# Adaptive-norm transformer block: masked attention, then feed-forward with ternary weights

A Trainium2 kernel in raw Bass, and a series of changes to it. Each change is traced through the code, then its result is given.

The kernel runs an attention phase and then a feed-forward phase, each as one program per engine that walks the batches in a software pipeline: a few unrolled iterations, a `Fori` loop over pairs of batches, and an unrolled tail. In the attention phase four slots of ten units interleave scores, exponentials, value products and projections, and two PSUM banks named `misc` are shared by many small uses whose order `misc_uses_before` counts. In the feed-forward phase four token tiles per batch pass through two normalisations, a ternary product with Gelu, a third normalisation and a second ternary product. Buffers such as `x1`, `base` and `gate` are double-buffered by batch parity. Semaphores that count uses or batches are what orders the engines and the DMAs.

## The inputs

The reference program's inputs, by name, type and shape:

~~~text
L0_attn_x: float32 [32, 512, 256]
L0_attn_Wqkv: float32 [256, 768]
L0_attn_Wout: float32 [256, 256]
L0_ffn_ln1_g: float32 [256]
L0_ffn_ln1_b: float32 [256]
L0_ffn_w1: float32 [1024, 256]
L0_ffn_b1: float32 [1024]
L0_ffn_ln2_g: float32 [1024]
L0_ffn_ln2_b: float32 [1024]
L0_ffn_w2: float32 [256, 1024]
L0_ffn_b2: float32 [256]
L0_c: float32 [32, 256]
L0_wmod: float32 [256, 1536]
~~~

## The kernel

This version passes the check below. Parts that the changes do not touch are left out, as marked.

~~~python
import numpy as np
import concourse.bass as bass
from concourse import mybir
from contextlib import ExitStack
F32 = mybir.dt.float32
F32R = mybir.dt.float32r
BF16 = mybir.dt.bfloat16
ALU = mybir.AluOpType
ACT = mybir.ActivationFunctionType
AX = mybir.AxisListType
P = 128
T = 512
NT = T // P
C = 256
KC = C // P
HEADS = 16
HD = C // HEADS
HG = 4
GROUPS = HEADS // HG
PAIRS = HEADS // 2
UNITS = 10
HID = 1024
KH = HID // P
EPS = 1e-5
MASKED = -1e30
MODS = 6 * C
M_ROW = 63
MISC_USES = (4, 6, 6, 4)
MISC_BEFORE = (0, 2, 5, 8)
MISC_PER_BATCH = 10
def wait(eng, sem, count):
    if isinstance(count, int) and count <= 0:
        return
    eng.wait_ge(sem, count)
def wait_apart(eng, sem, count, passed):
    wait(eng, sem, count)
    eng.sem_inc(passed, 1)
def misc_uses_before(b, slot, order):
    return (b + 1) * MISC_PER_BATCH + MISC_BEFORE[slot] + order // 2
def head_of(group, half, side):
    return HG * group + 2 * half + side
def attention_phase(nc, io, keep, ctx):
    def sb(name, shape, dt=F32):
        return ctx.enter_context(nc.sbuf_tensor(name, shape, dt))
    def pb(name):
        return ctx.enter_context(nc.psum_tensor(name, [P, 512], F32))
    def sem(name):
        return ctx.enter_context(nc.semaphore(name))
    NB = io["x"].shape[0]
# ... lines 50 to 112 left out
    FIRST, LAST = 4, NB - 2
    def there(n):
        return not isinstance(n, int) or 0 <= n < NB
    def iterations(eng, body, start):
        for b in range(start, FIRST):
            body(b, b // 2, b % 2)
        with eng.Fori(0, (LAST - FIRST) // 2) as i:
            for par in range(2):
                body(i * 2 + (FIRST + par), i + FIRST // 2, par)
        for b in range(LAST, NB + 2):
            body(b, b // 2, b % 2)
# ... lines 124 to 137 left out
    def h_t(q, k):
        return x[q][:, :, P * k:P * k + P]
    def tiles_of(a):
        return a[:, :].rearrange("p (t j) -> p t j", j=P)
    def w_qkv_in(k):
        return probs[k][:, PAIRS:UNITS, :].rearrange("p u n -> p (u n)")[:, 0:3 * C]
    EXACT = ((-1, 2), (-1, 3), (0, 0), (0, 1))
    VALUE = ((-1, 1), (-1, 2), (-1, 3), (0, 0))
    MAXT = ((-1, 3), (0, 0), (0, 1), (0, 2))
# ... lines 147 to 152 left out
    with nc.Block() as block:
        @block.sync
        def _(sp):
# ... lines 156 to 169 left out
            sp.dma_start(w_out[:, :, :], io["w_out"].rearrange("(k p) n -> p k n", p=P)).then_inc(w_out_in, 16)
            def body(b, hb, par):
                if isinstance(b, int) and b == -1:
                    additive_rows(sp, 0)
# ... lines 174 to 181 left out
                if there(n):
# ... lines 183 to 185 left out
                    wait(sp, gated_ok, KC * (n - 1))
                    sp.dma_start(gate[q][:, :], mod_rows[n, 2 * C:3 * C].partition_broadcast(P)).then_inc(gate_in[q], 16)
                n = b + 1
                if there(n):
# ... lines 190 to 201 left out
                if there(n):
                    for bank in range(2):
                        sp.wait_ge(misc_ok[bank], misc_uses_before(b, 2, 4 + bank) + 1)
                    sp.dma_start(x1_d[n], res[par][:, :, :]).then_inc(x1_out[par], 16)
            iterations(sp, body, -2)
            for i in range(2):
                sp.wait_ge(x1_out[i], 16 * (NB // 2))
        @block.gpsimd
        def _(pool):
            pool.memset(half_pow[:, :], -0.5)
            for i in range(2):
                ins = pool.memset(v_ones[i][:, :, :, :], 1.0)
            ins.then_inc(ones_ok, 1)
            def body(b, hb, par):
                if isinstance(b, int) and b == 0:
                    pool.wait_ge(rows_ok, 1)
                    pool.dma_start(mod_rows, rows).then_inc(setup_out, 16)
                    for i in range(4):
                        pool.wait_ge(tern_ok, i + 1)
                        pool.dma_start(io["tern"][:, 1024 * i:1024 * i + 1024],
                                     rounded[i % 2].bitcast(F32)).then_inc(tern_out[i % 2], 16)
                n = b - 2
                if there(n):
                    wait(pool, gate_in[par], 16 * hb)
                    wait(pool, wo_ps, 2 * n)
                    if isinstance(n, int) and n == 0:
                        pool.wait_ge(w_out_in, 16)
                    for k in range(KC):
                        wait(pool, gated_ok, KC * n + k)
                        pool.tensor_tensor(w_gated[:, :], w_out[:, k, :], gate[par][:, :], ALU.mult).then_inc(product_ok, 1)
                        pool.tensor_tensor(w_gated_hi[:, k, :], w_out[:, k, :], gate[par][:, :], ALU.mult).then_inc(ghi_ok, 1)
                        pool.wait_ge(product_ok, KC * n + k + 1)
                        pool.wait_ge(ghi_ok, KC * n + k + 1)
                        pool.tensor_tensor(w_gated_lo[:, k, :], w_gated[:, :], w_gated_hi[:, k, :].bitcast(F32),
                                           ALU.subtract).then_inc(gated_ok, 1)
                for s in range(4):
                    m, mg = MAXT[s]
                    if there(b + m):
                        pool.wait_ge(misc_ok[0], misc_uses_before(b, s, 0) + 1)
                        wait_apart(pool, ex_ps, GROUPS * UNITS * (b + m - 1), passed[0])
                        for half in range(2):
                            pool.dma_start(q_st[(par + m) % 2][M_ROW:P:64, 2 * mg + half, :].bitcast(F32),
                                           neg_max[mg % 2][8 * half:8 * half + 8, :].bitcast(F32)).then_inc(max_in[mg % 2], 16)
                    if s == 0 and there(b + 1):
                        for k in range(KC):
                            pool.wait_ge(hhi_ok, KC * (b + 1) + k + 1)
                            wait(pool, v_ps, 2 * (b + 1))
                            pool.tensor_tensor(tiles_of(h_lo[k]), h_t((par + 1) % 2, k), tiles_of(h_hi[k]).bitcast(F32),
                                               ALU.subtract).then_inc(hlo_ok, 1)
                    if s == 1 and isinstance(b, int) and b == -1:
                        additive_rows(pool, 1)
                    if s == 3 and there(b + 2):
                        pool.wait_ge(aggr_ok, b + 3)
                        wait_apart(pool, xhat_ok, b + 2, passed[0])
                        pool.tensor_scalar(var_eps[:, :], mean_var[:, :, 1], EPS, None, ALU.add).then_inc(var_ok, 1)
                        pool.wait_ge(var_ok, b + 3)
                        pool.tensor_tensor(rstd[:, :], var_eps[:, :], half_pow[:, :], ALU.pow).then_inc(rstd_ok, 1)
            iterations(pool, body, -2)
        @block.scalar
        def _(act):
            act.wait_ge(c_in, 16)
            act.activation(e_t, c_t, ACT.Exp, scale=-1.0).then_inc(exp_c_ok, 1)
            def body(b, hb, par):
                prep = there(b + 1)
                first = isinstance(b, int) and b == -1
                for s in range(4):
                    if first and s == 0:
# ... lines 269 to 273 left out
                    if first and s == 1:
                        act.wait_ge(raw_in, 16 * 4)
                        act.wait_ge(const_ok, 1)
                        for i in range(4):
                            wait(act, abs_ok, i)
                            act.activation(under, raw[i], ACT.Abs, accum_out=part[:, i:i + 1]).then_inc(abs_ok, 1)
                    if isinstance(b, int) and b == 0 and s == 2:
                        act.wait_ge(setup_out, 16)
                        act.wait_ge(tern_ok, 4)
                    e, g = EXACT[s]
                    n = b + e
                    v, vg = VALUE[s]
                    for u in range(UNITS):
                        if there(n):
                            act.wait_ge(ex_ps, GROUPS * UNITS * n + UNITS * g + u + 1)
                            if u == 0:
                                wait(act, pv_ps, GROUPS * n + g - 1)
                            act.activation(probs[g % 2][:, u, :], ex_bank[u % 2][:, :], ACT.Exp).then_inc(exp_ok, 1)
                        if (s, u) in ((0, 6), (1, 0)) and prep:
                            k = s
                            act.wait_ge(xt_ps, KC * (b + 1) + k + 1)
                            act.activation(h_t((par + 1) % 2, k), tiles_of(misc[k]), ACT.Identity,
                                           bias=mod_cols[:, k, bass.ds(b + 1, 1)],
                                           scale=mod_cols[:, 2 + k, bass.ds(b + 1, 1)]).then_inc(misc_ok[k], 1)
                        if s in (1, 2) and u in (4, 6) and prep:
                            which = "q_hi" if u == 4 else "k_hi"
                            use = 4 * (b + 1) + 2 * (s - 1) + (u - 4) // 2
                            act.wait_ge(qk_ps, use + 1)
                            if u == 4:
                                wait(act, stacked[s - 1], 24 * 16 * (b + 1))
                            act.activation(dense[which][:, s - 1, :], misc[(u - 4) // 2][:, :], ACT.Copy).then_inc(hi_ok, 1)
                        if s == 1 and u >= 8 and there(b - 2):
# ... lines 306 to 308 left out
                            act.activation(attn_hi[k], misc[k][:, :], ACT.Copy).then_inc(athi_ok, 1)
                        if s == 3 and u in (5, 7) and prep:
                            j = (u - 5) // 2
                            act.wait_ge(v_ps, 2 * (b + 1) + j + 1)
                            wait(act, pv_ps, GROUPS * b)
                            if isinstance(b, int) and b < 1:
                                act.wait_ge(ones_ok, 1)
                                wait(act, sum_ok, b + 1)
# ... lines 317 to 328 left out
        def _(dve):
            links = 0
            def link(ins):
                nonlocal links
                links += 1
                ins.then_inc(chain, 1)
                dve.wait_ge(chain, links)
            dve.wait_ge(exp_c_ok, 1)
            link(dve.tensor_scalar_add(d_t, e_t, 1.0))
            link(dve.reciprocal(e_t, d_t))
            dve.tensor_tensor(silu, c_t, e_t, ALU.mult).then_inc(silu_ok, 1)
            def constants():
                dve.wait_ge(mod_ok, 1)
                dve.tensor_copy(mod_cols[:, 0:2, :], col_ps[:, 0:2, :])
                dve.tensor_scalar_add(mod_cols[:, 2:4, :], col_ps[:, 2:4, :], 1.0).then_inc(mod_cols_ok, 1)
                dve.wait_ge(ident_in, 16)
                dve.wait_ge(const_in, 16 * 5)
                for k in range(KC):
                    dve.tensor_scalar(w_qkv_hi[:, k, 0:C], w_qkv_in(k)[:, 0:C], HD ** -0.5, None, ALU.mult)
                    dve.tensor_copy(w_qkv_hi[:, k, C:3 * C], w_qkv_in(k)[:, C:3 * C]).then_inc(dve_const, 1)
                    dve.wait_ge(dve_const, k + 1)
                    dve.scalar_tensor_tensor(out=w_qkv_lo[:, k, 0:C], in0=w_qkv_in(k)[:, 0:C], scalar=HD ** -0.5,
                                             in1=w_qkv_hi[:, k, 0:C].bitcast(F32), op0=ALU.mult, op1=ALU.subtract)
                    dve.tensor_tensor(w_qkv_lo[:, k, C:3 * C], w_qkv_in(k)[:, C:3 * C],
                                      w_qkv_hi[:, k, C:3 * C].bitcast(F32), ALU.subtract)
                for a, b_ in zip(rounded, (over, under)):
                    dve.tensor_copy(a, b_)
                dve.tensor_copy(masks[:, :, :], mask_in)
                dve.tensor_copy(ident_b[:, :], ident[:, :]).then_inc(const_ok, 1)
# ... lines 358 to 395 left out
            def statistics(n, half, q, t):
                if t == 0:
                    dve.wait_ge(x_in[q], 16 * (half + 1))
                    wait(dve, xhat_ok, n)
                    wait(dve, aggr_ok, n)
                ins = dve.bn_stats(stats[:, t, :], x[q][:, t, :])
                if t == NT - 1:
                    ins.then_inc(stats_ok, 1)
            def mean_and_variance(n):
                wait_apart(dve, stats_ok, n + 1, passed[1])
                for t in range(NT):
                    ins = dve.bn_aggr(mean_var[:, t, :], stats[:, t, :])
                ins.then_inc(aggr_ok, 1)
            def body(b, hb, par):
# ... lines 410 to 413 left out
                for s in range(4):
                    m, mg = MAXT[s]
                    for u in range(UNITS):
                        if s == 0 and u < NT and prep:
                            normalise_x(b + 1, (par + 1) % 2, u)
                            if isinstance(b, int) and b == -1 and u == NT - 1:
                                constants()
                        if there(b):
# ... lines 422 to 434 left out
                        if u == 2 and there(b + m):
# ... lines 436 to 438 left out
                            dve.tensor_scalar(neg_max[mg % 2][:, :], misc[0][0:16, 0:P], -1.0, None,
                                              ALU.mult).then_inc(misc_ok[0], 1)
                        if u == (4 if s == 0 else 3) and there(b - 1):
                            n_ot = GROUPS * (b - 1) + s
                            dve.wait_ge(ot_ps, n_ot + 1)
                            wait(dve, misc_ok[1], misc_uses_before(b - 1, 3, 1) + 1 if s == 0 else misc_uses_before(b, s - 1, 1) + 1)
                            ot = misc[1][:, :].rearrange("p (a c) -> p a c", c=32)
                            dve.reciprocal(recip[:, :], ot[:, :, HD]).then_inc(recip_ok, 1)
                            dve.wait_ge(recip_ok, n_ot + 1)
                            wait(dve, at_ps, 2 * (b - 2))
                            dve.tensor_tensor(
                                attn[(par + 1) % 2][:, :, 64 * s:64 * s + 64].rearrange("p i (h d) -> p i h d", d=HD),
                                ot[:, :, 0:HD].rearrange("p (i h) d -> p i h d", h=HG),
                                recip[:, :].rearrange("p (i h) -> p i h", h=HG).unsqueeze(3).to_broadcast([P, NT, HG, HD]),
                                ALU.mult).then_inc(misc_ok[1], 1)
                        if (s, u) in ((0, 7), (1, 1)) and prep:
                            k = s
                            dve.wait_ge(misc_ok[k], misc_uses_before(b, 0, 2 + k) + 1)
                            wait(dve, v_ps, 2 * (b + 1))
                            dve.tensor_copy(tiles_of(h_hi[k]), h_t((par + 1) % 2, k)).then_inc(hhi_ok, 1)
                        if (s, u) in ((1, 9), (2, 0)) and there(b - 2):
                            k = s - 1
                            dve.wait_ge(athi_ok, KC * (b - 2) + k + 1)
                            dve.tensor_tensor(attn_lo[k], misc[k][:, :], attn_hi[k].bitcast(F32),
                                              ALU.subtract).then_inc(misc_ok[k], 1)
                        if s in (1, 2) and u in (5, 7) and prep:
                            hi, lo = ("q_hi", "q_lo") if u == 5 else ("k_hi", "k_lo")
                            use = 4 * (b + 1) + 2 * (s - 1) + (u - 5) // 2
# ... lines 467 to 470 left out
                        if s == 3 and u < 2 and there(b - 2):
                            n, j = b - 2, u
                            dve.wait_ge(wo_ps, 2 * n + j + 1)
                            wait(dve, res_in[par], 16 * hb)
                            dve.tensor_tensor(res[par][:, 2 * j:2 * j + 2, :], res[par][:, 2 * j:2 * j + 2, :],
                                              misc[j][:, :].rearrange("p (t c) -> p t c", t=2), ALU.add).then_inc(misc_ok[j], 1)
                        if s == 3 and 2 <= u < 2 + NT and there(b + 2):
                            statistics(b + 2, hb + 1, par, u - 2)
                        if s == 3 and u == 7 and there(b + 2):
                            mean_and_variance(b + 2)
            iterations(dve, body, -2)
        @block.tensor
        def _(pe):
# ... lines 484 to 496 left out
            def misc_free(b, s, order):
                wait(pe, misc_ok[order % 2], misc_uses_before(b, s, order))
                return misc[order % 2]
            def misc_skip(b, s, order):
                wait(pe, misc_ok[order % 2], misc_uses_before(b, s, order))
                pe.sem_inc(misc_ok[order % 2], 1)
            def product(out, hi, lo, w_hi, w_lo, k):
                pe.matmul(out, lo, w_hi, start=(k == 0), stop=False)
                pe.matmul(out, hi, w_lo, start=False, stop=False)
                return pe.matmul(out, hi, w_hi, start=False, stop=(k == KC - 1))
            def steps(u):
                return 2 if u // 2 in (1, 3) else 1
# ... lines 509 to 576 left out
            def body(b, hb, par):
                prep = there(b + 1)
                for s in range(4):
# ... lines 580 to 582 left out
                    if isinstance(b, int) and b == -1 and s == 1:
                        pe.wait_ge(const_ok, 1)
                    if isinstance(b, int) and b == -1 and s == 3:
                        pe.wait_ge(ones_ok, 1)
                        pe.wait_ge(abs_ok, 4)
                        pe.matmul(sum_ps, ones, part[:, :], start=True, stop=True).then_inc(sum_ok, 1)
                    if isinstance(b, int) and b == 0 and s == 0:
                        pe.wait_ge(rows_in_ok, 1)
                        pe.wait_ge(sum_read, 1)
                    for u in range(UNITS):
# ... lines 593 to 611 left out
                        if u == (3 if s == 0 else 2):
                            if there(b - 1):
                                bank = misc_free(b, s, 1)
                                pe.wait_ge(osum_ok, GROUPS * (b - 1) + s + 1)
                                for i in range(NT):
                                    ins = pe.transpose(bank[:, P * i:P * i + P], o_sum[s % 2][:, P * i:P * i + P], ident[:, :])
                                ins.then_inc(ot_ps, 1)
                            else:
                                misc_skip(b, s, 1)
                        if s == 0 and u in (5, 9):
                            k = (u - 5) // 4
                            if prep:
                                bank = misc_free(b, s, 2 + k)
                                pe.wait_ge(xhat_ok, b + 2)
                                for t in range(NT):
                                    ins = pe.transpose(bank[:, P * t:P * t + P], x[(par + 1) % 2][:, t, P * k:P * k + P], ident[:, :])
                                ins.then_inc(xt_ps, 1)
                            else:
                                misc_skip(b, s, 2 + k)
                        if s in (1, 2) and u in (3, 5):
                            j = (u - 3) // 2
                            if prep:
                                bank = misc_free(b, s, 2 + j)
                                pe.wait_ge(hlo_ok, KC * (b + 2))
                                col = C * j + P * (s - 1)
                                for k in range(KC):
                                    pe.matmul(bank[:, :], w_qkv_lo[:, k, col:col + P], h_hi[k][:, :], start=(k == 0), stop=False)
                                    pe.matmul(bank[:, :], w_qkv_hi[:, k, col:col + P], h_lo[k][:, :], start=False, stop=False)
                                    ins = pe.matmul(bank[:, :], w_qkv_hi[:, k, col:col + P], h_hi[k][:, :],
                                                    start=False, stop=(k == KC - 1))
                                ins.then_inc(qk_ps, 1)
                            else:
                                misc_skip(b, s, 2 + j)
                        if s == 1 and u in (8, 9):
                            k = u - 8
                            if there(b - 2):
                                bank = misc_free(b, s, 4 + k)
                                pe.wait_ge(misc_ok[1], misc_uses_before(b - 1, 3, 1) + 1)
                                for t in range(NT):
                                    ins = pe.transpose(bank[:, P * t:P * t + P], attn[par][:, t, P * k:P * k + P], ident[:, :])
                                ins.then_inc(at_ps, 1)
                            else:
                                misc_skip(b, s, 4 + k)
                        if s == 2 and u in (7, 9):
                            j = (u - 7) // 2
                            if there(b - 2):
                                bank = misc_free(b, s, 4 + j)
                                for i in range(KC):
                                    pe.wait_ge(misc_ok[i], misc_uses_before(b, 1, 4 + i) + 1)
                                pe.wait_ge(gated_ok, KC * (b - 1))
                                for t in range(2):
                                    for k in range(KC):
                                        tok = P * (2 * j + t)
                                        ins = product(bank[:, C * t:C * t + C], attn_hi[k][:, tok:tok + P], attn_lo[k][:, tok:tok + P],
# ... lines 666 to 669 left out
                        if s == 3 and u in (4, 6):
                            j = (u - 4) // 2
                            if prep:
                                bank = misc_free(b, s, 2 + j)
                                for t in range(2):
                                    for k in range(KC):
                                        tok = P * (2 * j + t)
                                        ins = product(bank[:, C * t:C * t + C], h_hi[k][:, tok:tok + P], h_lo[k][:, tok:tok + P],
                                                      w_qkv_hi[:, k, 2 * C:3 * C], w_qkv_lo[:, k, 2 * C:3 * C], k)
                                ins.then_inc(v_ps, 1)
# ... lines 680 to 682 left out
def ffn_phase(nc, io, keep, ctx):
    def sb(name, shape, dt=F32):
        return ctx.enter_context(nc.sbuf_tensor(name, shape, dt))
    def pb(name, n):
        return ctx.enter_context(nc.psum_tensor(name, [P, n], F32))
    def sem(name):
        return ctx.enter_context(nc.semaphore(name))
    NB = io["x"].shape[0]
# ... lines 691 to 751 left out
    FIRST, LAST = 4, NB - 2
    def there(n):
        return not isinstance(n, int) or 0 <= n < NB
    def iterations(eng, body):
        for b in range(-2, FIRST):
            body(b, b // 2, b % 2)
        with eng.Fori(0, (LAST - FIRST) // 2) as i:
            for par in range(2):
                body(i * 2 + (FIRST + par), i + FIRST // 2, par)
        for b in range(LAST, NB + 1):
            body(b, b // 2, b % 2)
    def previous(b, t):
        return (b, t - 1) if t else (b - 1, NT - 1)
    def back(b, t, steps):
        for _ in range(steps):
            b, t = previous(b, t)
        return b, t
    def tile_of(b, t):
        return NT * b + t
    with nc.Block() as block:
        @block.sync
        def _(sp):
            def constants():
                for a, n in ((ln1_g, "ln1_g"), (ln1_b, "ln1_b"), (ln2_b, "ln2_b")):
                    sp.dma_start(a[:, :], io[n]).then_inc(const_in, 16)
                sp.dma_start(b1_two[:, :], io["b1"].partition_broadcast(2)).then_inc(const_in, 16)
                sp.dma_start(g2[:, :], io["ln2_g"].partition_broadcast(P)).then_inc(const_in, 16)
                sp.dma_start(b2_all[:, :], io["b2"].partition_broadcast(P)).then_inc(const_in, 16)
                sp.dma_start(tern1[:, :].bitcast(F32), io["tern"][:, 0:KC * HID]).then_inc(tern_in, 16)
                sp.dma_start(tern2[:, :].bitcast(F32), io["tern"][:, KC * HID:]).then_inc(tern_in, 16)
            def body(b, hb, par):
                odd = 1 - par
                if there(b + 2):
                    wait(sp, xh_ok, b + 1)
                    sp.dma_start(x1[par][:, :, :], x1_d[b + 2]).then_inc(x1_in[par], 16)
                    wait(sp, h0_ok, b + 1)
                    sp.dma_start(shift_scale[par][:, :, :],
                                 mod_rows[b + 2, 3 * C:5 * C].rearrange("(a c) -> a c", a=2).partition_broadcast(P)).then_inc(ss_in[par], 16)
                if there(b):
                    wait(sp, out_left[par], 16 * hb)
                    sp.dma_start(base[par][:, :, :], x1_d[b]).then_inc(base_in[par], 16)
                if isinstance(b, int) and b == -2:
                    constants()
                if there(b + 1):
                    wait(sp, y_ok, NT * b)
                    sp.dma_start(gate[odd][:, :], mod_rows[b + 1, 5 * C:6 * C].partition_broadcast(P)).then_inc(gate_in[odd], 16)
                if there(b - 1):
                    sp.wait_ge(out_ok, NT * b)
                    sp.dma_start(out_d[b - 1], base[odd][:, :, :]).then_inc(out_left[odd], 16)
            iterations(sp, body)
            for i in range(2):
                sp.wait_ge(out_left[i], 16 * (NB // 2))
        @block.gpsimd
        def _(pool):
            pool.memset(half_pow[:, :], -0.5).then_inc(pow_ok, 1)
            pool.wait_ge(pow_ok, 1)
            def rstd(i, n):
                pool.wait_ge(ag_ok[i], n + 1)
                wait_apart(pool, (xh_ok, h1_ok)[i], n, passed[0])
                pool.tensor_scalar(ve[i][:, :], mv[i][:, :, 1], EPS, None, ALU.add).then_inc(ve_ok[i], 1)
                pool.wait_ge(ve_ok[i], n + 1)
                pool.tensor_tensor(rs[i][:, :], ve[i][:, :], half_pow[:, :], ALU.pow).then_inc(rs_ok[i], 1)
            def body(b, hb, par):
                odd = 1 - par
                n = b + 1
                for t in range(NT):
                    mb, mt = previous(b, t)
                    if there(mb):
                        tile = tile_of(mb, mt)
                        pool.wait_ge(usq_ok, tile + 1)
                        wait_apart(pool, y_ok, tile - 3, passed[0])
                        pool.tensor_scalar(uve[mt % 2][:, :], usq[mt % 2][:, :], 1.0 / HID, EPS, ALU.mult, ALU.add).then_inc(uve_ok, 1)
                        pool.wait_ge(uve_ok, tile + 1)
                        pool.tensor_tensor(urs[mt][:, :], uve[mt % 2][:, :], half_pow[:, 0:1], ALU.pow).then_inc(urs_ok, 1)
                    if there(b - 1):
                        pool.wait_ge(y_ok, tile_of(b - 1, t) + 1)
                        pool.tensor_tensor(base[odd][:, t, :], base[odd][:, t, :], y[t % 2][:, :], ALU.add).then_inc(out_ok, 1)
                    if there(n) and t == 0:
                        rstd(1, n)
                    if there(n) and t >= 2:
                        j = t - 2
                        pool.wait_ge(hhi_ok, 2 * n + j + 1)
                        wait(pool, up_ok, NT * (n - 1))
                        pool.tensor_tensor(h_lo[odd][:, :, 2 * P * j:2 * P * j + 2 * P], hf[j][:, :, :],
                                           h_hi[odd][:, :, 2 * P * j:2 * P * j + 2 * P].bitcast(F32),
                                           ALU.subtract).then_inc(hlo_ok, 1)
                    if there(b + 2) and t == 1:
                        rstd(0, b + 2)
                    if there(b + 2) and t == 2:
                        pool.wait_ge(xh_ok, b + 3)
                        pool.wait_ge(ss_in[par], 16 * (hb + 2))
                        wait(pool, h1_ok, b + 2)
                        ss = shift_scale[par]
                        pool.tensor_tensor(h0[:, :, :], xh[:, :, :], ss[:, 1, :].unsqueeze(1).to_broadcast([P, NT, C]),
                                           ALU.mult).then_inc(scaled_ok, 1)
                        pool.wait_ge(scaled_ok, b + 3)
                        pool.tensor_tensor(h0[:, :, :], h0[:, :, :], ss[:, 0, :].unsqueeze(1).to_broadcast([P, NT, C]),
                                           ALU.add).then_inc(h0_ok, 1)
                    if there(b) and t == 3:
                        pool.wait_ge(gate_in[par], 16 * (hb + 1))
                        wait(pool, base_ok, b)
                        if isinstance(b, int) and b == 0:
                            pool.wait_ge(row_ok, 1)
                        pool.tensor_tensor(gated_const[:, :], gate[par][:, :], const_row[:, :], ALU.mult).then_inc(gc_ok, 1)
                        pool.wait_ge(gc_ok, b + 1)
                        pool.wait_ge(base_in[par], 16 * (hb + 1))
                        pool.tensor_tensor(base[par][:, :, :], base[par][:, :, :],
                                           gated_const[:, :].unsqueeze(1).to_broadcast([P, NT, C]), ALU.add).then_inc(base_ok, 1)
            iterations(pool, body)
        @block.scalar
        def _(act):
            def gain_and_shift(n, j):
                if isinstance(n, int) and n == 0:
                    act.wait_ge(const_in, 16 * 6)
                act.wait_ge(xt_ok, 2 * n + j + 1)
                wait(act, hlo_ok, 2 * (n - 1) + j + 1)
                for k in range(KC):
                    ins = act.activation(hf[j][:, k, :].rearrange("p (t c) -> p t c", t=2),
                                         xt_ps[:, :].rearrange("p (t k c) -> p k t c", t=2, k=KC)[:, k],
                                         ACT.Identity, bias=ln1_b[:, k:k + 1], scale=ln1_g[:, k:k + 1])
                ins.then_inc(hf_ok, 1)
            def body(b, hb, par):
                odd = 1 - par
                n = b + 1
                for t in range(NT):
                    bb, bt = back(b, t, 2)
                    if there(bb):
                        tile = tile_of(bb, bt)
                        act.wait_ge(ut_ok, tile + 1)
                        wait(act, down_ok, tile - 1)
                        act.activation(u_hi[bt % 2][:, :], ut_ps[:, :], ACT.Copy).then_inc(uhi_ok, 1)
                    if t >= 2 and there(n):
                        gain_and_shift(n, t - 2)
                    mb, mt = previous(b, t)
                    if there(mb):
                        tile = tile_of(mb, mt)
                        act.wait_ge(mean_ok, tile + 1)
                        wait(act, uve_ok, tile - 1)
                        wait(act, usq_ok, tile)
                        act.activation(squares[:, :], u_act[mt % 2][:, :], ACT.Square, bias=minus_mean[mt % 2][:, 0:1],
                                       accum_out=usq[mt % 2][:, 0:1]).then_inc(usq_ok, 1)
                    if there(b):
                        tile = tile_of(b, t)
                        act.wait_ge(up_ok, tile + 1)
                        wait(act, uc_ok, tile - 1)
                        act.activation(u_act[t % 2][:, :], up_ps[t % 2][:, :], ACT.Gelu,
                                       scale=inv_scale[:, 0:1], accum_out=usum[t % 2][:, 0:1]).then_inc(gelu_ok, 1)
            iterations(act, body)
        @block.vector
        def _(dve):
# ... lines 902 to 907 left out
            def constants():
                dve.wait_ge(const_in, 16 * 6)
                dve.tensor_copy(shift_l[:, :, :], ln2_b[:, :].unsqueeze(2).to_broadcast([P, KH, P])).then_inc(shift_ok, 1)
                link(dve.memset(tmp_c[0:2, 0:P], 1.0))
                link(dve.tensor_copy(ones2[:, :], tmp_c[0:2, 0:P]))
                link(dve.tensor_scalar(b1_s[:, :], b1_two[:, :], scale[0:2, 0:1], None, ALU.mult))
                link(dve.tensor_copy(b1_hi[:, :], b1_s[:, :]))
                link(dve.tensor_scalar(minus_row1[:, :], ident[0:2, 1:2], -1.0, None, ALU.mult))
                dve.scalar_tensor_tensor(out=bias1[:, :], in0=b1_hi[:, :].bitcast(F32), scalar=minus_row1[:, 0:1],
                                         in1=b1_s[:, :], op0=ALU.mult, op1=ALU.add)
                dve.tensor_scalar(gain2[:, :], g2[:, :], inv_scale[:, 1:2], None, ALU.mult).then_inc(const_ok, 1)
            def constant_row():
                dve.wait_ge(const_ps_ok, 1)
                link(dve.tensor_scalar(tmp_c[:, :], down_ps[:, 0:C], inv_scale[:, 1:2], None, ALU.mult))
                dve.tensor_tensor(const_row[:, :], tmp_c[:, :], b2_all[:, :], ALU.add).then_inc(row_ok, 1)
            def statistics(i, n, src):
                wait(dve, ag_ok[i], n)
                for t in range(NT):
                    ins = dve.bn_stats(stats[:, t, :], src[:, t, :])
                ins.then_inc(st_ok[i], 1)
                wait_apart(dve, st_ok[i], n + 1, passed[1])
                for t in range(NT):
                    ins = dve.bn_aggr(mv[i][:, t, :], stats[:, t, :])
                ins.then_inc(ag_ok[i], 1)
            def normalise(i, n, dst, src, done):
                dve.wait_ge(rs_ok[i], n + 1)
                for t in range(NT):
                    ins = dve.tensor_scalar(dst[:, t, :], src[:, t, :], mv[i][:, t, 0:1], rs[i][:, t:t + 1], ALU.subtract, ALU.mult)
                ins.then_inc(done, 1)
            def round_h(n, odd, j):
                dve.wait_ge(hf_ok, 2 * n + j + 1)
                wait(dve, up_ok, NT * (n - 1))
                dve.tensor_copy(h_hi[odd][:, :, 2 * P * j:2 * P * j + 2 * P], hf[j][:, :, :]).then_inc(hhi_ok, 1)
            def body(b, hb, par):
                odd = 1 - par
                n = b + 1
                if isinstance(b, int) and b == -1:
                    constants()
                if isinstance(b, int) and b == 0:
                    constant_row()
                for t in range(NT):
                    if there(b - 1):
                        tile = tile_of(b - 1, t)
                        dve.wait_ge(down_ok, tile + 1)
                        dve.wait_ge(urs_ok, tile + 1)
                        dve.wait_ge(gate_in[odd], 16 * (hb + (par - 1) // 2 + 1))
                        wait(dve, out_ok, tile - 1)
                        dve.scalar_tensor_tensor(out=y[t % 2][:, :], in0=down_ps[:, C * (t % 2):C * (t % 2) + C],
                                                 scalar=urs[t][:, 0:1], in1=gate[odd][:, :],
                                                 op0=ALU.mult, op1=ALU.mult).then_inc(y_ok, 1)
                    mb, mt = previous(b, t)
                    if there(mb):
                        tile = tile_of(mb, mt)
                        dve.wait_ge(gelu_ok, tile + 1)
                        wait(dve, usq_ok, tile - 1)
                        dve.tensor_scalar(minus_mean[mt % 2][:, :], usum[mt % 2][:, :], -1.0 / HID, None, ALU.mult).then_inc(mean_ok, 1)
                        dve.wait_ge(mean_ok, tile + 1)
                        wait(dve, ut_ok, tile - 1)
                        dve.scalar_tensor_tensor(out=u_c[mt % 2][:, :], in0=u_act[mt % 2][:, :], scalar=minus_mean[mt % 2][:, 0:1],
                                                 in1=gain2[:, :], op0=ALU.add, op1=ALU.mult).then_inc(uc_ok, 1)
                    bb, bt = back(b, t, 2)
                    if there(bb):
                        tile = tile_of(bb, bt)
                        dve.wait_ge(uhi_ok, tile + 1)
                        wait(dve, down_ok, tile - 1)
                        dve.tensor_tensor(u_lo[bt % 2][:, :], ut_ps[:, :], u_hi[bt % 2][:, :].bitcast(F32),
                                          ALU.subtract).then_inc(ulo_ok, 1)
                    if there(n) and t == 0:
                        dve.wait_ge(h0_ok, n + 1)
                        if not isinstance(n, int) or n > 0:
                            dve.wait_ge(h1_ok, n)
                            dve.wait_ge(ag_ok[0], n + 1)
                        statistics(1, n, h0)
                    if there(n) and t == 1:
                        wait(dve, xt_ok, 2 * n)
                        normalise(1, n, h1, h0, h1_ok)
                    if there(n) and t >= 2:
                        round_h(n, odd, t - 2)
                    if there(b + 2) and t == 1:
                        dve.wait_ge(x1_in[par], 16 * (hb + 2))
                        wait(dve, xh_ok, b + 2)
                        wait(dve, ag_ok[1], b + 2)
                        statistics(0, b + 2, x1[par])
                    if there(b + 2) and t == 2:
                        wait(dve, scaled_ok, b + 2)
                        normalise(0, b + 2, xh, x1[par], xh_ok)
            iterations(dve, body)
        @block.tensor
        def _(pe):
            def transpose_h(n, j):
                pe.wait_ge(h1_ok, n + 1)
                wait(pe, hf_ok, 2 * n + j)
                for tt in range(2):
                    for k in range(KC):
                        ins = pe.transpose(xt_ps[:, P * (KC * tt + k):P * (KC * tt + k) + P],
                                           h1[:, 2 * j + tt, P * k:P * k + P], ident[:, :])
                ins.then_inc(xt_ok, 1)
            def body(b, hb, par):
                odd = 1 - par
                n = b + 1
                if isinstance(b, int) and b == 0:
                    pe.wait_ge(const_ok, 1)
                for t in range(NT):
                    if isinstance(b, int) and b == -1 and t == 1:
                        pe.wait_ge(tern_in, 16 * 2)
                        pe.wait_ge(shift_ok, 1)
# ... lines 1014 to 1027 left out
                    if there(b):
# ... lines 1029 to 1032 left out
                        for half in range(2):
                            out = up_ps[t % 2][:, 512 * half:512 * half + 512]
                            pe.matmul(out, ones2[:, :], bias1[:, 512 * half:512 * half + 512], start=True, stop=False)
                            for k in range(KC):
                                w = tern1[:, HID * k + 512 * half:HID * k + 512 * half + 512]
                                pe.matmul(out, h_lo[par][:, k, tok], w, start=False, stop=False)
                                ins = pe.matmul(out, h_hi[par][:, k, tok], w, start=False, stop=(k == KC - 1))
                        ins.then_inc(up_ok, 1)
                    bb, bt = back(b, t, 3)
                    if there(bb):
                        tile = tile_of(bb, bt)
                        pe.wait_ge(ulo_ok, tile + 1)
                        if isinstance(bb, int) and tile == 0:
                            pe.wait_ge(row_ok, 1)
                        wait(pe, y_ok, tile)
                        out = down_ps[:, C * (bt % 2):C * (bt % 2) + C]
# ... lines 1049 to 1054 left out
def adaln_block(nc, io):
    NB = io["x"].shape[0]
    io["mod_rows"] = nc.dram_tensor("mod_rows", [NB, MODS], F32, kind="Internal").ap()
    io["tern"] = nc.dram_tensor("tern", [P, KC * HID + KH * C], F32, kind="Internal").ap()
    io["x1"] = nc.dram_tensor("x1_rows", [NB, T, C], F32, kind="Internal").ap()
    with ExitStack() as whole:
        def sb(name, shape, dt=F32):
            return whole.enter_context(nc.sbuf_tensor(name, shape, dt))
# ... lines 1063 to 1068 left out
def round_12(a):
    m, e = np.frexp(a)
    return np.ldexp(np.rint(np.ldexp(m, 12)), e - 12)
# ... lines 1072 to 1091 left out
def constants():
    q, k = alibi_rows()
    mask = np.where(np.arange(P)[None, :] > np.arange(P)[:, None], MASKED, 0.0).astype(np.float32)
    return {"q_rows": q, "k_rows": k, "mask": np.stack([mask, mask.T], 1), "ident": np.eye(P, dtype=np.float32)}
def by_partition(vector):
    return np.asarray(vector).reshape(-1, P).T
# ... lines 1098 to 1105 left out
def kernel(**inputs):
# ... lines 1107 to 1110 left out
    io = {n: nc.dram_tensor(f"in_{n}", a.shape, mybir.dt.from_np(a.dtype), kind="ExternalInput").ap()
          for n, a in arrays.items()}
    io["out"] = nc.dram_tensor("out", arrays["x"].shape, F32, kind="ExternalOutput").ap()
# ... lines 1114 to 1117 left out
~~~

## The check

Each version is built for the chip and then run in the instruction-level simulator with its race detector on. The run must end, and the outputs must be finite and agree with the reference within bounds. A version can fail by a data race (a PSUM bank conflict among them), a semaphore race, a deadlock, NaN or inf, wrong values, a read of memory that it has not written, or a refusal by the build. The simulator fills memory that was never written with NaN and refuses most reads of bytes that still belong to an earlier tile.

## Change 1, to the kernel above

~~~diff
--- before.py
+++ after.py
@@ -972,23 +972,26 @@
                         wait(dve, down_ok, tile - 1)
                         dve.tensor_tensor(u_lo[bt % 2][:, :], ut_ps[:, :], u_hi[bt % 2][:, :].bitcast(F32),
                                           ALU.subtract).then_inc(ulo_ok, 1)
+                    if there(n) and t == 1:
+                        wait(dve, xt_ok, 2 * n)
+                        normalise(1, n, h1, h0, h1_ok)
+                    if there(n) and t >= 2:
+                        j = t - 2
+                        dve.wait_ge(hf_ok, 2 * n + j + 1)
+                        wait(dve, up_ok, NT * (n - 1))
+                        dve.tensor_copy(h_hi[odd][:, :, 2 * P * j:2 * P * j + 2 * P], hf[j][:, :, :]).then_inc(hhi_ok, 1)
                     if there(n) and t == 0:
                         dve.wait_ge(h0_ok, n + 1)
                         if not isinstance(n, int) or n > 0:
                             dve.wait_ge(h1_ok, n)
                             dve.wait_ge(ag_ok[0], n + 1)
                         statistics(1, n, h0)
-                    if there(n) and t == 1:
-                        wait(dve, xt_ok, 2 * n)
-                        normalise(1, n, h1, h0, h1_ok)
-                    if there(n) and t >= 2:
-                        round_h(n, odd, t - 2)
-                    if there(b + 2) and t == 1:
+                    if there(b + 2) and t == 2:
                         dve.wait_ge(x1_in[par], 16 * (hb + 2))
                         wait(dve, xh_ok, b + 2)
                         wait(dve, ag_ok[1], b + 2)
                         statistics(0, b + 2, x1[par])
-                    if there(b + 2) and t == 2:
+                    if there(b + 2) and t == 3:
                         wait(dve, scaled_ok, b + 2)
                         normalise(0, b + 2, xh, x1[par], xh_ok)
             iterations(dve, body)
~~~

In `ffn_phase`, the vector engine runs `statistics(0, b + 2, ...)` at `t == 2` and `normalise(0, b + 2, ...)` at `t == 3`, each one step later, and the `round_h` code is inlined higher up. Two things are to be checked: whether the gpsimd waits on `ag_ok[0]` and `xh_ok` form no cycle with the vector engine's waits, and whether each use of `stats` ends before `stats` is rewritten.

In gpsimd's step 1, `rstd(0, b + 2)` waits for `ag_ok[0]` at `b + 3`, which the vector engine now adds in step 2. Before that, the vector engine needs `hf_ok` at `2 * n + 1`, which leads through `gain_and_shift` and `transpose_h` to `normalise(1, n, h1, h0, h1_ok)` in step 1 and to gpsimd's `rstd(1, n)` in step 0. The `h0` update in gpsimd's step 2 waits for `xh_ok` at `b + 3` from vector step 3. That step needs `rs_ok[0]` and `out_ok` at `4 * b - 2`, both from gpsimd's step 1, and `scaled_ok` at `b + 2` from the previous batch. Each need points to an earlier gpsimd step, so no circle closes.

`statistics(0, b + 2, x1[par])` writes `stats` after waiting for `ag_ok[1]` at `b + 2`, which the last `bn_aggr` of `statistics(1, n, h0)` adds. The next batch's `statistics(1, n, h0)` waits for `ag_ok[0]` at its own `n + 1`. At `n == 0` the `h0_ok` wait covers this, since `h0` derives from `rs_ok[0]`. Every use ends before the rewrite.

Verdict: it passes the check.

Result: the version passed the check.

## Change 2, to the kernel above

~~~diff
--- before.py
+++ after.py
@@ -289,8 +289,8 @@
                             if u == 0:
                                 wait(act, pv_ps, GROUPS * n + g - 1)
                             act.activation(probs[g % 2][:, u, :], ex_bank[u % 2][:, :], ACT.Exp).then_inc(exp_ok, 1)
-                        if (s, u) in ((0, 6), (1, 0)) and prep:
-                            k = s
+                        if s == 0 and u in (6, 8) and prep:
+                            k = (u - 6) // 2
                             act.wait_ge(xt_ps, KC * (b + 1) + k + 1)
                             act.activation(h_t((par + 1) % 2, k), tiles_of(misc[k]), ACT.Identity,
                                            bias=mod_cols[:, k, bass.ds(b + 1, 1)],
@@ -451,8 +451,8 @@
                                 ot[:, :, 0:HD].rearrange("p (i h) d -> p i h d", h=HG),
                                 recip[:, :].rearrange("p (i h) -> p i h", h=HG).unsqueeze(3).to_broadcast([P, NT, HG, HD]),
                                 ALU.mult).then_inc(misc_ok[1], 1)
-                        if (s, u) in ((0, 7), (1, 1)) and prep:
-                            k = s
+                        if s == 0 and u in (7, 9) and prep:
+                            k = (u - 7) // 2
                             dve.wait_ge(misc_ok[k], misc_uses_before(b, 0, 2 + k) + 1)
                             wait(dve, v_ps, 2 * (b + 1))
                             dve.tensor_copy(tiles_of(h_hi[k]), h_t((par + 1) % 2, k)).then_inc(hhi_ok, 1)
@@ -618,8 +618,8 @@
                                 ins.then_inc(ot_ps, 1)
                             else:
                                 misc_skip(b, s, 1)
-                        if s == 0 and u in (5, 9):
-                            k = (u - 5) // 4
+                        if s == 0 and u in (5, 7):
+                            k = (u - 5) // 2
                             if prep:
                                 bank = misc_free(b, s, 2 + k)
                                 pe.wait_ge(xhat_ok, b + 2)
@@ -787,9 +787,6 @@
                     wait(sp, h0_ok, b + 1)
                     sp.dma_start(shift_scale[par][:, :, :],
                                  mod_rows[b + 2, 3 * C:5 * C].rearrange("(a c) -> a c", a=2).partition_broadcast(P)).then_inc(ss_in[par], 16)
-                if there(b):
-                    wait(sp, out_left[par], 16 * hb)
-                    sp.dma_start(base[par][:, :, :], x1_d[b]).then_inc(base_in[par], 16)
                 if isinstance(b, int) and b == -2:
                     constants()
                 if there(b + 1):
@@ -815,6 +812,16 @@
                 odd = 1 - par
                 n = b + 1
                 for t in range(NT):
+                    if there(b) and t == 1:
+                        pool.wait_ge(gate_in[par], 16 * (hb + 1))
+                        wait(pool, base_ok, b)
+                        if isinstance(b, int) and b == 0:
+                            pool.wait_ge(row_ok, 1)
+                        pool.tensor_tensor(gated_const[:, :], gate[par][:, :], const_row[:, :], ALU.mult).then_inc(gc_ok, 1)
+                        pool.wait_ge(gc_ok, b + 1)
+                        wait(pool, out_left[par], 16 * hb)
+                        pool.tensor_tensor(base[par][:, :, :], x1[par][:, :, :],
+                                           gated_const[:, :].unsqueeze(1).to_broadcast([P, NT, C]), ALU.add).then_inc(base_ok, 1)
                     mb, mt = previous(b, t)
                     if there(mb):
                         tile = tile_of(mb, mt)
~~~

The second `xt_ps` transpose moves to unit 7 of `s == 0`, and its readers move from `s == 1` into `s == 0`; in `ffn_phase` the DMA into `base` goes, and a gpsimd block at `t == 1` forms `base[par]` from `x1[par]` and `gated_const`. Two things are to be checked: whether `x1[par]` holds batch `b` when that block reads it, and whether every remaining wait on `base_in[par]` is met.

SP's body for batch `b` runs `wait(sp, xh_ok, b + 1)` and then starts `sp.dma_start(x1[par][:, :, :], x1_d[b + 2])`. So `x1[par]` passes to batch `b + 2` once batch `b` has been normalised. At `b == 0` one `xh_ok` suffices, and the vector engine gave it in its `b == -2` pass. The DMA then takes `x1_in[0]` from 16 to 32.

The new gpsimd read of `x1[0]` stands at `b == 0`, `t == 1`, behind `gate_in[0]`, `row_ok` and `gc_ok`; its waits on `base_ok` and `out_left[0]` have count 0 and return at once. None of these orders it against the load of batch 2, and SP's wait does not count `base_ok`. The read races the DMA, which is replacing the batch 0 rows it wants.

The deleted DMA carried the increment of `base_in[par]`, yet the `t == 3` block still waits for `16 * (hb + 1)`. That second fault would stop gpsimd at `t == 3`; the read at `t == 1` comes first in its program.

Verdict: it fails with a data race.

Result: the version failed with a data race.

~~~text
RaceCondition: Single-core race (core 0)
READ(f_x10) without proper synchronization with prior op WRITE(f_x10) that updates f_x1_in0 to 32, but this READ only waited on f_x1_in0 >= 16. The prior op is SDMA packets on HWDGE queue of SP (qSPDynamicHW) engines 0,1,2,3,4,5,6,7,8,9,10,11,12,13,14,15 (#1698 on engine 0).
Prior Instruction I-9152 :  SP DMACopy wait:S[f_xh]>=1 out=[dt.float32@f_x10_set:[[1024, 128], [256, 4], [1, 256]]] in=[dt.float32@x1_rows_set+262144:[[256, 128], [32768, 4], [1, 256]]] queue=qSPDynamicHW mode=Copy oob_is_err=True cce_op=AluOpType.bypass single_packet=False ant_dge_precooked=True  update:S[f_x1_in0]+=16
[cut]
~~~

## Change 3, to the kernel above

~~~diff
--- before.py
+++ after.py
@@ -289,8 +289,8 @@
                             if u == 0:
                                 wait(act, pv_ps, GROUPS * n + g - 1)
                             act.activation(probs[g % 2][:, u, :], ex_bank[u % 2][:, :], ACT.Exp).then_inc(exp_ok, 1)
-                        if (s, u) in ((0, 6), (1, 0)) and prep:
-                            k = s
+                        if s == 0 and u in (6, 8) and prep:
+                            k = (u - 6) // 2
                             act.wait_ge(xt_ps, KC * (b + 1) + k + 1)
                             act.activation(h_t((par + 1) % 2, k), tiles_of(misc[k]), ACT.Identity,
                                            bias=mod_cols[:, k, bass.ds(b + 1, 1)],
@@ -451,8 +451,8 @@
                                 ot[:, :, 0:HD].rearrange("p (i h) d -> p i h d", h=HG),
                                 recip[:, :].rearrange("p (i h) -> p i h", h=HG).unsqueeze(3).to_broadcast([P, NT, HG, HD]),
                                 ALU.mult).then_inc(misc_ok[1], 1)
-                        if (s, u) in ((0, 7), (1, 1)) and prep:
-                            k = s
+                        if s == 0 and u in (7, 9) and prep:
+                            k = (u - 7) // 2
                             dve.wait_ge(misc_ok[k], misc_uses_before(b, 0, 2 + k) + 1)
                             wait(dve, v_ps, 2 * (b + 1))
                             dve.tensor_copy(tiles_of(h_hi[k]), h_t((par + 1) % 2, k)).then_inc(hhi_ok, 1)
@@ -618,8 +618,8 @@
                                 ins.then_inc(ot_ps, 1)
                             else:
                                 misc_skip(b, s, 1)
-                        if s == 0 and u in (5, 9):
-                            k = (u - 5) // 4
+                        if s == 0 and u in (5, 7):
+                            k = (u - 5) // 2
                             if prep:
                                 bank = misc_free(b, s, 2 + k)
                                 pe.wait_ge(xhat_ok, b + 2)
~~~

The second transpose behind `xt_ps` moves to unit 7 of `s == 0`, and its scalar and vector readers move from `s == 1` to units 8 and 9 of `s == 0`. Two things are to be checked: whether `misc[1]` is released by its previous reader without needing later tensor work, and whether `h_t` is written only after the transposes have read that half of `x`.

Bank `misc[1]` holds the `ot_ps` transposes from unit 3 of `s == 0` when the moved transposes want it. `misc_free(b, s, 2 + k)` with `k` 1 waits for `misc_ok[1]` at `10 * (b + 1) + 1`. The vector multiply into `attn` at unit 4 adds that count. Besides `recip_ok`, from the vector engine's own reciprocal, its waits are `ot_ps` from tensor unit 3, and `misc_ok[1]` at `10 * b + 9` and `at_ps` at `2 * (b - 2)`, both from earlier iterations. Where batch `b - 1` is absent, `misc_skip` adds the count. The scalar reader at unit 8 makes it +2, which the vector copy at unit 9 and the next bank use in slot 1 await. The release needs nothing issued after unit 7.

`h_t(q, k)` is the half `x[q][:, :, P * k:P * k + P]`. Four transposes read that half, and the last adds `xt_ps`. The Trainium skill, "TensorE: Matmul & The Clock Gate", states that matmuls, of which a transpose is one, complete in program order. So `xt_ps` at `KC * (b + 1) + k + 1` means that half `k` has been read. The write of half 0 at unit 6 touches other columns than the transposes of half 1.

Verdict: it passes the check.

Result: the version passed the check.
